# A change to a kernel

A Trainium2 kernel in Tile. Each change is traced through the code before it is run; then its result is given, and at the end why.

## The inputs

From the reference program:

~~~python
kernel_name = 'mk_seq_preln_d2_jaxref_r4_9f7fee'
~~~

The reference program's inputs, by name, type and shape:

~~~text
L0_attn_inputs: float32 [8, 1024, 256]
L0_attn_attn_mask: bool [256, 256]
L0_attn_Wq: float32 [256, 256]
L0_attn_bq: float32 [256]
L0_attn_Wk: float32 [256, 256]
L0_attn_bk: float32 [256]
L0_attn_Wv: float32 [256, 256]
L0_attn_bv: float32 [256]
L0_attn_Wo: float32 [256, 256]
L0_attn_bo: float32 [256]
L0_attn_ln1_g: float32 [256]
L0_attn_ln1_b: float32 [256]
L0_attn_W1: float32 [256, 1024]
L0_attn_b1: float32 [1024]
L0_attn_W2: float32 [1024, 256]
L0_attn_b2: float32 [256]
L0_attn_ln2_g: float32 [256]
L0_attn_ln2_b: float32 [256]
L0_ffn_w1: float32 [256, 1024]
L0_ffn_b1: float32 [1024]
L0_ffn_w2: float32 [1024, 256]
L0_ffn_b2: float32 [256]
L1_attn_W_qkv: float32 [768, 256]
L1_attn_b_qkv: float32 [768]
L1_ffn_w_gate: float32 [704, 256]
L1_ffn_w_up: float32 [704, 256]
L1_ffn_w_down: float32 [256, 704]
~~~

## The kernel

This version passes the check below.

~~~python
from contextlib import ExitStack
import concourse.bass as bass
import concourse.tile as tile
from concourse import mybir
from concourse._compat import with_exitstack
from concourse.masks import make_block_diagonal, make_identity, make_upper_triangular
F32 = mybir.dt.float32
I32 = mybir.dt.int32
AF = mybir.ActivationFunctionType
ALU = mybir.AluOpType
AX = mybir.AxisListType
P = 128
D = 256
H = 16
DH = D // H
FF = 1024
NF = FF // P
INTER = 704
QB = 16
G = 4
GT = G * P
LN_EPS = 1e-5
ATT_EPS = 1e-6
INTER_TILES = [(t * P, min(P, INTER - t * P)) for t in range((INTER + P - 1) // P)]
@with_exitstack
def block_stack_kernel(ctx: ExitStack, tc: tile.TileContext, a: dict, out: bass.AP):
    nc = tc.nc
    x_dram = a["L0_attn_inputs"]
    B, L, _ = x_dram.shape
    NCH = L // P
    NG = NCH // G
    const = ctx.enter_context(tc.tile_pool(name="const", bufs=1))
    big = ctx.enter_context(tc.tile_pool(name="big", bufs=1))
    wk = ctx.enter_context(tc.tile_pool(name="wk", bufs=2))
    sm = ctx.enter_context(tc.tile_pool(name="sm", bufs=4))
    ps = ctx.enter_context(tc.tile_pool(name="ps", bufs=6, space=bass.MemoryType.PSUM))
    pt = ctx.enter_context(tc.tile_pool(name="pt", bufs=2, space=bass.MemoryType.PSUM))
    def mm_bank():
        bank = ps.tile([P, 512], F32, tag="mm", name="mm")
        return bank
    def t256(name):
        t = wk.tile([P, D], F32, tag="t256", name=name, bufs=8)
        return t
    def t512(name):
        t = wk.tile([P, 512], F32, tag="t512", name=name, bufs=15)
        return t
    def r256(name):
        t = big.tile([P, D], F32, tag="r256", name=name, bufs=11)
        return t
    def r512(name):
        t = big.tile([P, 512], F32, tag="r512", name=name, bufs=10)
        return t
    def r1024(name):
        t = big.tile([P, G, D], F32, tag="r1024", name=name, bufs=7)
        return t
    def small(shape, name, bufs=4):
        t = sm.tile(shape, F32, tag=name, name=name, bufs=bufs)
        return t
    def load_row(name, width):
        t = const.tile([P, width], F32, tag=f"b_{name}", name=f"b_{name}")
        nc.sync.dma_start(out=t, in_=a[name].partition_broadcast(P))
        return t
    def load_tiles(name, width, kt):
        t = const.tile([P, kt, width], F32, tag=f"w_{name}", name=f"w_{name}")
        nc.sync.dma_start(out=t, in_=a[name].rearrange("(k p) n -> p k n", p=P))
        return t
    def load_cols(name, n):
        t = const.tile([P, n], F32, tag=f"c_{name}", name=f"c_{name}")
        nc.sync.dma_start(out=t, in_=a[name])
        return t
    ident = const.tile([P, P], F32, name="ident")
    make_identity(nc, ident)
    triu = const.tile([P, P], F32, name="triu")
    make_upper_triangular(nc, triu)
    ones = const.tile([P, P], F32, name="ones")
    nc.vector.memset(ones, 1.0)
    bdiag = const.tile([P, P], F32, name="bdiag")
    make_block_diagonal(nc, bdiag, DH)
    parity = const.tile([P, 2], F32, name="parity")
    nc.vector.tensor_reduce(
        parity, bdiag.rearrange("p (g e d) -> p e g d", e=2, d=DH), AX.XY, ALU.max
    )
    neghalf = const.tile([P, 1], F32, name="neghalf")
    nc.vector.memset(neghalf, -0.5)
    pos_i = const.tile([P, NCH], I32, name="pos_i")
    nc.gpsimd.iota(pos_i, pattern=[[P, NCH]], base=1, channel_multiplier=1)
    pos = const.tile([P, NCH], F32, name="pos")
    nc.vector.tensor_copy(pos, pos_i)
    rpos = const.tile([P, NCH], F32, name="rpos")
    nc.vector.reciprocal(rpos, pos)
    def load_x(s):
        tiles = []
        for g in range(NG):
            xg = r1024("xg")
            nc.sync.dma_start(
                out=xg,
                in_=x_dram[s, g * GT : (g + 1) * GT, :].rearrange("(c p) d -> p c d", p=P),
            )
            tiles.append(xg)
        return tiles
    x_next = load_x(0)
    wqkv = const.tile([P, 2, 3 * D], F32, name="wqkv")
    bqkv = const.tile([P, 3 * D], F32, name="bqkv")
    for i, n in enumerate("qkv"):
        nc.sync.dma_start(
            out=wqkv[:, :, i * D : (i + 1) * D],
            in_=a[f"L0_attn_W{n}"].rearrange("(k p) n -> p k n", p=P),
        )
        nc.sync.dma_start(
            out=bqkv[:, i * D : (i + 1) * D], in_=a[f"L0_attn_b{n}"].partition_broadcast(P)
        )
    wo = load_tiles("L0_attn_Wo", D, 2)
    bo = load_row("L0_attn_bo", D)
    ln1g, ln1b = load_row("L0_attn_ln1_g", D), load_row("L0_attn_ln1_b", D)
    w1 = load_tiles("L0_attn_W1", FF, 2)
    b1 = load_cols("L0_attn_b1", NF)
    w2 = load_tiles("L0_attn_W2", D, NF)
    b2 = load_row("L0_attn_b2", D)
    ln2g, ln2b = load_row("L0_attn_ln2_g", D), load_row("L0_attn_ln2_b", D)
    fw1 = load_tiles("L0_ffn_w1", FF, 2)
    fb1 = load_cols("L0_ffn_b1", NF)
    fw2 = load_tiles("L0_ffn_w2", D, NF)
    fb2 = load_row("L0_ffn_b2", D)
    wsm = load_tiles("L1_attn_W_qkv", 3 * D, 2)
    bsm = load_cols("L1_attn_b_qk", 4)
    bsv = load_row("L1_attn_b_v", D)
    wgT = const.tile([P, 2, INTER], F32, name="wgT")
    wuT = const.tile([P, 2, INTER], F32, name="wuT")
    wdT = const.tile([P, len(INTER_TILES), D], F32, name="wdT")
    def ln_stats(src):
        st = small([P, 6], "ln_st")
        nc.vector.bn_stats(st, src)
        mv = small([P, 2], "ln_mv")
        nc.vector.bn_aggr(mv, st)
        ve = small([P, 1], "ln_ve")
        nc.gpsimd.tensor_scalar(ve, mv[:, 1:2], LN_EPS, 1.0, ALU.add, ALU.mult)
        rstd = small([P, 1], "ln_rstd")
        nc.gpsimd.tensor_tensor(rstd, ve, neghalf, ALU.pow)
        return mv[:, 0:1], rstd
    def layernorm(dst, src):
        mean, rstd = ln_stats(src)
        nc.vector.tensor_scalar(dst, src, mean, rstd, ALU.subtract, ALU.mult)
    def layernorm_affine(dst, src, gain, shift):
        mean, rstd = ln_stats(src)
        nc.vector.scalar_tensor_tensor(src, src, mean, gain, ALU.subtract, ALU.mult)
        nc.vector.scalar_tensor_tensor(dst, src, rstd, shift, ALU.mult, ALU.add)
    def transposed(dst, srcs, copy):
        bank = pt.tile([P, 4, P], F32, tag="tr", name="tr")
        for i, src in enumerate(srcs):
            nc.tensor.transpose(bank[:, i, :], src, ident)
        copy(dst, bank[:, : len(srcs), :])
    def halves(t):
        return [t[:, 0:P], t[:, P : 2 * P]]
    def ffn(inT, wa, ba, func, wb, finish):
        hidden = []
        for f in range(NF):
            bank = mm_bank()
            for k in range(2):
                nc.tensor.matmul(
                    bank,
                    lhsT=wa[:, k, f * P : (f + 1) * P],
                    rhs=inT[:, k, :],
                    start=k == 0,
                    stop=k == 1,
                )
            hf = t512("hidden")
            nc.scalar.activation(hf, bank, func, bias=ba[:, f : f + 1])
            hidden.append(hf)
            if f % 2:
                next(weight_pieces, None)
            yield
        for c in range(G):
            bank = mm_bank()
            for f in range(NF):
                nc.tensor.matmul(
                    bank[:, :D],
                    lhsT=hidden[f][:, c * P : (c + 1) * P],
                    rhs=wb[:, f, :],
                    start=f == 0,
                    stop=f == NF - 1,
                )
            finish(c, bank[:, :D])
            yield
    def blocks(t, width):
        return t[:, :width].rearrange("p (b e) -> p b e", e=QB)
    def fp4(src, dst, rows, width, temp, ties_exact):
        nb = width // QB
        src, dst = src[:rows, :width], dst[:rows, :width]
        amax = small([P, INTER // QB], "q_amax", 2)[:rows, :nb]
        nc.vector.tensor_reduce(
            amax, blocks(src, width), AX.X, ALU.max, apply_absolute_value=True
        )
        s = small([P, INTER // QB], "q_s", 2)[:rows, :nb]
        r = small([P, INTER // QB], "q_r", 2)[:rows, :nb]
        nc.vector.tensor_scalar(s, amax, 1.0 / 6.0, None, ALU.mult)
        nc.vector.scalar_tensor_tensor(r, s, -4.0, amax, ALU.mult, ALU.add)
        nc.vector.scalar_tensor_tensor(r, s, -2.0, r, ALU.mult, ALU.add)
        nc.vector.scalar_tensor_tensor(s, r, 1.0 / 6.0, s, ALU.mult, ALU.add)
        nc.vector.tensor_scalar(s, s, 1e-12, None, ALU.max)
        mag = temp("q_mag")[:rows, :width]
        nc.scalar.activation(mag, src, AF.Abs)
        nc.scalar.activation(src, src, AF.Sign)
        lo = temp("q_lo")[:rows, :width]
        hi = temp("q_hi")[:rows, :width]
        def wide(v):
            return v.unsqueeze(2).to_broadcast([rows, nb, QB])
        if ties_exact:
            over = temp("q_over")[:rows, :width]
            def above(dst_, mid):
                nc.vector.scalar_tensor_tensor(
                    blocks(dst_, width), wide(s), mid, blocks(mag, width), ALU.mult, ALU.is_lt
                )
            def add_above(acc, mid):
                above(over, mid)
                nc.vector.tensor_tensor(acc, acc, over, ALU.add)
            above(hi, 5.0)
            nc.vector.tensor_scalar(hi, hi, 2.0, None, ALU.mult)
            above(lo, 0.25)
        else:
            rs = r
            nc.vector.reciprocal(rs, s)
            nc.vector.tensor_tensor(blocks(mag, width), blocks(mag, width), wide(rs), ALU.mult)
            def add_above(acc, mid):
                nc.vector.scalar_tensor_tensor(acc, mag, mid, acc, ALU.is_gt, ALU.add)
            nc.vector.tensor_scalar(hi, mag, 5.0, 2.0, ALU.is_gt, ALU.mult)
            nc.vector.tensor_scalar(lo, mag, 0.25, None, ALU.is_gt)
        for mid in (3.5, 2.5):
            add_above(hi, mid)
        for mid in (0.75, 1.25, 1.75):
            add_above(lo, mid)
        nc.vector.scalar_tensor_tensor(lo, hi, 2.0, lo, ALU.mult, ALU.add)
        nc.vector.tensor_scalar(s, s, 0.5, None, ALU.mult)
        nc.vector.tensor_tensor(blocks(lo, width), blocks(lo, width), wide(s), ALU.mult)
        nc.gpsimd.tensor_tensor(dst, lo, src, ALU.mult)
    def t704(name):
        t = wk.tile([P, INTER], F32, tag="t704", name=name, bufs=6)
        return t
    def fp4_weights():
        for name, dstT in (("L1_ffn_w_gate", wgT), ("L1_ffn_w_up", wuT)):
            for r0, rows in INTER_TILES:
                raw = t704("w_raw")
                nc.sync.dma_start(out=raw[:rows, :D], in_=a[name][r0 : r0 + rows, :])
                quant = t704("w_quant")
                fp4(raw, quant, rows, D, t704, True)
                bank = pt.tile([P, 4, P], F32, tag="tr", name="tr")
                for k in range(2):
                    nc.tensor.transpose(
                        bank[:, k, :rows], quant[:rows, k * P : (k + 1) * P], ident[:rows, :rows]
                    )
                nc.scalar.copy(dstT[:, :, r0 : r0 + rows], bank[:, 0:2, :rows])
                yield
        for n in range(2):
            raw = t704("w_raw")
            nc.sync.dma_start(out=raw, in_=a["L1_ffn_w_down"][n * P : (n + 1) * P, :])
            quant = t704("w_quant")
            fp4(raw, quant, P, INTER, t704, True)
            for k, (f0, rows) in enumerate(INTER_TILES):
                bank = pt.tile([P, 4, P], F32, tag="tr", name="tr")
                nc.tensor.transpose(bank[:rows, 0, :], quant[:, f0 : f0 + rows], ident)
                nc.scalar.copy(wdT[:rows, k, n * P : (n + 1) * P], bank[:rows, 0, :])
            yield
    def heads(t):
        return t.rearrange("p (h d) -> p h d", d=DH)
    def per_head(v, n=H):
        return v.unsqueeze(2).to_broadcast([P, n, DH])
    def cumulated(cur, before):
        bank = mm_bank()
        for i, cols in enumerate((slice(D, 2 * D), slice(0, D))):
            dst = bank[:, i * D : (i + 1) * D]
            nc.tensor.matmul(dst, lhsT=triu, rhs=cur[:, cols], start=True, stop=before is None)
            if before is not None:
                nc.tensor.matmul(dst, lhsT=ones, rhs=before[:, cols], start=False, stop=True)
        return bank
    def summed(before, cur):
        t = wk.tile([P, 512], F32, tag="carry", name="carry", bufs=3)
        if before is None:
            nc.gpsimd.tensor_copy(t, cur)
        else:
            nc.gpsimd.tensor_tensor(t, before, cur, ALU.add)
        return t
    def staggered(stages, n, between=None):
        for step in range(n + len(stages) - 1):
            for k in range(len(stages) - 1, -1, -1):
                if 0 <= step - k < n:
                    stages[k](step - k)
                    if between is not None:
                        between()
    weight_pieces = fp4_weights()
    for s in range(B):
        xs = x_next
        qk, v4, res = [], [], []
        for c in range(NCH):
            g, i = divmod(c, G)
            n0 = t256("n0")
            layernorm(n0, xs[g][:, i, :])
            n0T = t256("n0T").rearrange("p (k t) -> p k t", k=2)
            transposed(n0T, halves(n0), nc.scalar.copy)
            rc = r256("res0")
            nc.gpsimd.tensor_tensor(rc, n0, bo, ALU.add)
            res.append(rc)
            bank, vbank = mm_bank(), mm_bank()
            for k in range(2):
                nc.tensor.matmul(
                    bank, lhsT=n0T[:, k, :], rhs=wqkv[:, k, : 2 * D], start=k == 0, stop=k == 1
                )
            for k in range(2):
                nc.tensor.matmul(
                    vbank[:, :D],
                    lhsT=n0T[:, k, :],
                    rhs=wqkv[:, k, 2 * D :],
                    start=k == 0,
                    stop=k == 1,
                )
            qkc = r512("qk")
            nc.vector.tensor_tensor(qkc, bank, bqkv[:, : 2 * D], ALU.add)
            nc.scalar.activation(qkc, qkc, AF.Sigmoid)
            qk.append(qkc)
            if i == 0:
                vg = r1024("v4")
                v4.append(vg)
            nc.vector.tensor_tensor(v4[g][:, i, :], vbank[:, :D], bqkv[:, 2 * D :], ALU.add)
        if s + 1 < B:
            x_next = load_x(s + 1)
        groups = range(NG)
        s1 = [small([P, G, 2 * H], "s1", 2) for _ in groups]
        s2 = [small([P, G, 2 * H], "s2", 2) for _ in groups]
        r1 = [small([P, G, 2 * H], "r1", 2) for _ in groups]
        def head_sums(dst, c, cur, before):
            qke = t512("qke")
            nc.vector.tensor_scalar(qke, qk[c], ATT_EPS, None, ALU.add)
            bank = cumulated(cur, before)
            nc.vector.scalar_tensor_tensor(qke, bank, ATT_EPS, qke, ALU.add, ALU.mult)
            nc.vector.tensor_reduce(dst, heads(qke), AX.X, ALU.add)
        def over_heads(v, g, n):
            return v[:, g * G : (g + 1) * G].unsqueeze(2).to_broadcast([P, G, n])
        carry = None
        for c in range(NCH):
            head_sums(s1[c // G][:, c % G, :], c, qk[c], carry)
            carry = summed(carry, qk[c]) if c + 1 < NCH else None
        carry = None
        for g in groups:
            nc.vector.reciprocal(r1[g], s1[g])
            flow = small([P, G, 2 * H], "flow", 2)
            nc.vector.tensor_tensor(flow, r1[g], over_heads(pos, g, 2 * H), ALU.mult)
            for i in range(G):
                c = g * G + i
                w = t512("w")
                nc.vector.tensor_tensor(
                    heads(w), heads(qk[c]), per_head(flow[:, i, :], 2 * H), ALU.mult
                )
                head_sums(s2[g][:, i, :], c, w, carry)
                carry = summed(carry, w) if c + 1 < NCH else None
        oscale = []
        sum_e = None
        for g in groups:
            nc.vector.tensor_tensor(s2[g], s2[g], over_heads(rpos, g, 2 * H), ALU.mult)
            ex = small([P, G, 2 * H], "ex", 2)
            nc.vector.tensor_scalar(ex[:, :, :H], s2[g][:, :, :H], -1.0, None, ALU.mult)
            nc.vector.tensor_scalar(ex[:, :, H:], s2[g][:, :, H:], 1.0, -1.0, ALU.min, ALU.max)
            nc.scalar.activation(ex, ex, AF.Exp)
            osc = small([P, G, H], "oscale", 2)
            nc.vector.tensor_scalar(osc, ex[:, :, :H], 1.0, None, ALU.add)
            nc.vector.reciprocal(osc, osc)
            nc.vector.tensor_tensor(osc, osc, r1[g][:, :, :H], ALU.mult)
            oscale.append(osc)
            before = small([P, G, H], "before", 2)
            if sum_e is None:
                nc.gpsimd.memset(before[:, 0, :], 0.0)
            else:
                nc.gpsimd.tensor_copy(before[:, 0, :], sum_e)
            for i in range(1, G):
                nc.gpsimd.tensor_tensor(
                    before[:, i, :], before[:, i - 1, :], ex[:, i - 1, H:], ALU.add
                )
            sum_e = small([P, H], "sum_e", 2)
            nc.gpsimd.tensor_tensor(sum_e, before[:, G - 1, :], ex[:, G - 1, H:], ALU.add)
            ebank = mm_bank()[:, : G * H].rearrange("p (c h) -> p c h", h=H)
            nc.tensor.matmul(ebank, lhsT=triu, rhs=ex[:, :, H:], start=True, stop=False)
            nc.tensor.matmul(ebank, lhsT=ones, rhs=before, start=False, stop=True)
            comp = small([P, G, H], "comp", 2)
            nc.vector.reciprocal(comp, ebank)
            nc.vector.tensor_tensor(comp, comp, ex[:, :, H:], ALU.mult)
            nc.vector.tensor_tensor(comp, comp, over_heads(pos, g, H), ALU.mult)
            vh = v4[g].rearrange("p c (h d) -> p (c h) d", d=DH)
            nc.vector.tensor_tensor(
                vh, vh, per_head(comp.rearrange("p c h -> p (c h)"), G * H), ALU.mult
            )
        now = {"kv": None}
        qkTs, scored, hs, hTs, fills = {}, {}, {}, {}, []
        def score(c):
            qkT = qkTs[c] = t512("qkT").rearrange("p (k t) -> p k t", k=4)
            transposed(qkT, halves(qk[c]) + halves(qk[c][:, D:]), nc.scalar.copy)
            qz = t512("qz").rearrange("p (k e t) -> p k e t", k=2, e=2)
            for e in range(2):
                nc.vector.tensor_scalar(
                    qz[:, :, e, :], qkT[:, 0:2, :], parity[:, e : e + 1], None, ALU.mult
                )
            scored[c] = []
            for r in range(4):
                rows = slice(32 * r, 32 * r + 32)
                bank = mm_bank()
                for k in range(2):
                    nc.tensor.matmul(
                        bank[:, k * D : (k + 1) * D],
                        lhsT=qkT[rows, 2 + k, :],
                        rhs=qz[rows, k, :, :],
                        start=True,
                        stop=True,
                    )
                sc = t512("sc").rearrange("p (n t) -> p n t", n=4)
                nc.vector.tensor_tensor(
                    sc,
                    bank.rearrange("p (n t) -> p n t", n=4),
                    triu.unsqueeze(1).to_broadcast([P, 4, P]),
                    ALU.mult,
                )
                scored[c].append(sc)
        def attend(c):
            g, i = divmod(c, G)
            kv, qkT, scores = now["kv"], qkTs.pop(c), scored.pop(c)
            bank = mm_bank()
            for k in range(2):
                if kv is not None:
                    nc.tensor.matmul(
                        bank[:, k * P : (k + 1) * P],
                        lhsT=qkT[:, k, :],
                        rhs=kv[:, k, :],
                        start=True,
                        stop=False,
                        skip_group_check=True,
                    )
                for n in range(H // 2):
                    h = k * (H // 2) + n
                    r, e = divmod(n, 2)
                    nc.tensor.matmul(
                        bank[:, h * DH : (h + 1) * DH],
                        lhsT=scores[r][:, 2 * k + e, :],
                        rhs=v4[g][:, i, h * DH : (h + 1) * DH],
                        start=kv is None,
                        stop=True,
                        skip_group_check=True,
                    )
            xo = hs[c] = t256("xo")
            nc.vector.tensor_tensor(
                heads(xo), heads(bank[:, :D]), per_head(oscale[g][:, i, :]), ALU.mult
            )
            if c + 1 == NCH:
                return
            kvbank = mm_bank()
            for k in range(2):
                nc.tensor.matmul(
                    kvbank[:, k * P : (k + 1) * P],
                    lhsT=qk[c][:, D + k * P : D + (k + 1) * P],
                    rhs=v4[g][:, i, k * P : (k + 1) * P],
                    start=True,
                    stop=True,
                )
            new = t256("kv").rearrange("p (k t) -> p k t", k=2)
            nc.vector.tensor_tensor(
                new,
                kvbank[:, :D].rearrange("p (k t) -> p k t", k=2),
                bdiag.unsqueeze(1).to_broadcast([P, 2, P]),
                ALU.mult,
            )
            kept = now["kv"] = wk.tile([P, 2, P], F32, tag="kv_sum", name="kv_sum", bufs=2)
            if kv is None:
                nc.gpsimd.tensor_copy(kept, new)
            else:
                nc.gpsimd.tensor_tensor(kept, kv, new, ALU.add)
        def project(c):
            g, i = divmod(c, G)
            xoT = t256("xoT").rearrange("p (k t) -> p k t", k=2)
            transposed(xoT, halves(hs[c]), nc.scalar.copy)
            bank = mm_bank()
            for k in range(2):
                nc.tensor.matmul(
                    bank[:, :D], lhsT=xoT[:, k, :], rhs=wo[:, k, :], start=k == 0, stop=k == 1
                )
            u = t256("u")
            nc.vector.tensor_tensor(u, bank[:, :D], res[c], ALU.add)
            hs[c] = t256("h")
            layernorm_affine(hs[c], u, ln1g, ln1b)
            nc.gpsimd.tensor_tensor(res[c], hs[c], b2, ALU.add)
            nc.gpsimd.tensor_tensor(xs[g][:, i, :], xs[g][:, i, :], ln2b, ALU.add)
        def turn(c):
            g, i = divmod(c, G)
            if i == 0:
                ht = r1024("hT")
                hTs[g] = ht.rearrange("p c d -> p (c d)").rearrange("p (k t) -> p k t", k=2)
            transposed(hTs[g][:, :, i * P : (i + 1) * P], halves(hs.pop(c)), nc.scalar.copy)
            if i == G - 1:
                def finish(j, y):
                    u, xc = t256("u"), res[g * G + j]
                    nc.vector.tensor_tensor(u, y, xc, ALU.add)
                    layernorm_affine(xc, u, ln2g, xs[g][:, j, :])
                fills.append(ffn(hTs[g], w1, b1, AF.Gelu, w2, finish))
        def fill():
            while fills:
                try:
                    return next(fills[0])
                except StopIteration:
                    fills.pop(0)
        staggered([score, attend, project, turn], NCH, fill)
        while fills:
            fill()
        n2T = []
        for g in range(NG):
            nT = r1024("nT").rearrange("p c d -> p (c d)").rearrange("p (k t) -> p k t", k=2)
            for i in range(G):
                xc = res[g * G + i]
                n = t256("n")
                layernorm(n, xc)
                transposed(nT[:, :, i * P : (i + 1) * P], halves(n), nc.scalar.copy)
                nc.gpsimd.tensor_tensor(xc, xc, fb2, ALU.add)
            n2 = r1024("n2T").rearrange("p c d -> p (c d)").rearrange("p (k t) -> p k t", k=2)
            n2T.append(n2)
            def finish(i, y):
                xc = res[g * G + i]
                nc.vector.tensor_tensor(xc, y, xc, ALU.add)
                n = t256("n")
                layernorm(n, xc)
                transposed(n2[:, :, i * P : (i + 1) * P], halves(n), nc.scalar.copy)
            for _ in ffn(nT, fw1, fb1, AF.Relu, fw2, finish):
                pass
        qT = [[None] * NG for _ in range(2)]
        kT = [[None] * NG for _ in range(2)]
        vt = []
        for g in range(NG):
            for e in range(4):
                bank = mm_bank()
                for k in range(2):
                    nc.tensor.matmul(
                        bank,
                        lhsT=wsm[:, k, e * P : (e + 1) * P],
                        rhs=n2T[g][:, k, :],
                        start=k == 0,
                        stop=k == 1,
                    )
                if e < 2:
                    dst = qT[e][g] = r512("qT")
                    nc.vector.tensor_scalar(
                        dst, bank, bsm[:, e : e + 1], 1.0 / 16.0, ALU.add, ALU.mult
                    )
                else:
                    dst = kT[e - 2][g] = r512("kT")
                    nc.scalar.activation(dst, bank, AF.Identity, bias=bsm[:, e : e + 1])
            vg = r1024("vt")
            vt.append(vg)
            for i in range(G):
                bank = mm_bank()
                for k in range(2):
                    nc.tensor.matmul(
                        bank[:, :D],
                        lhsT=n2T[g][:, k, i * P : (i + 1) * P],
                        rhs=wsm[:, k, 2 * D :],
                        start=k == 0,
                        stop=k == 1,
                    )
                nc.vector.tensor_tensor(vg[:, i, :], bank[:, :D], bsv, ALU.add)
        for _ in weight_pieces:
            pass
        probs, normed, hids = {}, {}, {}
        def attention(c):
            g, i = divmod(c, G)
            mx = small([P, NG], "mx")
            banks = []
            for kb in groups:
                bank = mm_bank()
                for e in range(2):
                    nc.tensor.matmul(
                        bank,
                        lhsT=qT[e][g][:, i * P : (i + 1) * P],
                        rhs=kT[e][kb],
                        start=e == 0,
                        stop=e == 1,
                    )
                nc.vector.tensor_reduce(mx[:, kb : kb + 1], bank, AX.X, ALU.max)
                banks.append(bank)
            nmax = small([P, 1], "nmax")
            nc.vector.tensor_reduce(nmax, mx, AX.X, ALU.max, negate=True)
            sums = small([P, NG], "sums")
            probs[c] = [sums]
            for kb in groups:
                prob = t512("prob")
                nc.scalar.activation(
                    prob, banks[kb], AF.Exp, bias=nmax, accum_out=sums[:, kb : kb + 1]
                )
                probs[c].append(prob)
        def values(c):
            sums, *prob = probs.pop(c)
            probT = []
            for kb in groups:
                tp = t512("probT").rearrange("p (k t) -> p k t", k=G)
                transposed(
                    tp,
                    [prob[kb][:, j * P : (j + 1) * P] for j in range(G)],
                    nc.scalar.copy if kb % 2 else nc.vector.tensor_copy,
                )
                probT.append(tp)
            rsum = small([P, 1], "rsum")
            nc.vector.tensor_reduce(rsum, sums, AX.X, ALU.add)
            nc.vector.reciprocal(rsum, rsum)
            bank = mm_bank()
            for j in range(NCH):
                nc.tensor.matmul(
                    bank[:, :D],
                    lhsT=probT[j // G][:, j % G, :],
                    rhs=vt[j // G][:, j % G, :],
                    start=j == 0,
                    stop=j == NCH - 1,
                )
            nc.vector.scalar_tensor_tensor(res[c], bank[:, :D], rsum, res[c], ALU.mult, ALU.add)
            n = normed[c] = t256("n3")
            layernorm(n, res[c])
            fp4(n, n, P, D, t256, False)
        def gate(c):
            xqT = t256("xqT").rearrange("p (k t) -> p k t", k=2)
            transposed(xqT, halves(normed.pop(c)), nc.scalar.copy)
            hid = hids[c] = t704("hid")
            for j0 in range(0, INTER, INTER // 2):
                cols = slice(j0, j0 + INTER // 2)
                gb, ub = mm_bank()[:, : INTER // 2], mm_bank()[:, : INTER // 2]
                for bank, wT in ((gb, wgT), (ub, wuT)):
                    for k in range(2):
                        nc.tensor.matmul(
                            bank,
                            lhsT=xqT[:, k, :],
                            rhs=wT[:, k, cols],
                            start=k == 0,
                            stop=k == 1,
                        )
                nc.scalar.activation(hid[:, cols], gb, AF.Silu)
                nc.vector.tensor_tensor(hid[:, cols], hid[:, cols], ub, ALU.mult)
            fp4(hid, hid, P, INTER, t704, False)
        def down(c):
            hid = hids.pop(c)
            hqT = [t512("hqT").rearrange("p (k t) -> p k t", k=4) for _ in range(2)]
            transposed(hqT[0], [hid[:, f0 : f0 + P] for f0, _ in INTER_TILES[:4]], nc.scalar.copy)
            bank = pt.tile([P, 4, P], F32, tag="tr", name="tr")
            for k, (f0, rows) in enumerate(INTER_TILES[4:]):
                nc.tensor.transpose(bank[:rows, k, :], hid[:, f0 : f0 + rows], ident)
                nc.scalar.copy(hqT[1][:rows, k, :], bank[:rows, k, :])
            bank = mm_bank()
            for k, (f0, rows) in enumerate(INTER_TILES):
                nc.tensor.matmul(
                    bank[:, :D],
                    lhsT=hqT[k // 4][:rows, k % 4, :],
                    rhs=wdT[:rows, k, :],
                    start=k == 0,
                    stop=k == len(INTER_TILES) - 1,
                )
            y = t256("y")
            nc.vector.tensor_tensor(y, bank[:, :D], res[c], ALU.add)
            nc.sync.dma_start(out=out[s, c * P : (c + 1) * P, :], in_=y)
        staggered([attention, values, gate, down], NCH)
def layout(inputs):
    import numpy as np
    a = {
        k: np.ascontiguousarray(v)
        for k, v in inputs.items()
        if k not in ("L0_attn_attn_mask", "L1_attn_W_qkv", "L1_attn_b_qkv")
    }
    for name in ("L0_attn_b1", "L0_ffn_b1"):
        a[name] = np.ascontiguousarray(a[name].reshape(NF, P).T)
    w, b = np.asarray(inputs["L1_attn_W_qkv"]), np.asarray(inputs["L1_attn_b_qkv"])
    a["L1_attn_W_qkv"] = np.ascontiguousarray(w.T)
    a["L1_attn_b_qk"] = np.ascontiguousarray(b[: 2 * D].reshape(4, P).T)
    a["L1_attn_b_v"] = np.ascontiguousarray(b[2 * D :])
    return a
def program(arrays):
    import concourse.bacc as bacc
    nc = bacc.Bacc("TRN2", target_bir_lowering=False, num_devices=1)
    args = {
        n: nc.dram_tensor(f"in_{n}_dram", v.shape, mybir.dt.from_np(v.dtype), kind="ExternalInput").ap()
        for n, v in arrays.items()
    }
    out = nc.dram_tensor("out_0_dram", arrays["L0_attn_inputs"].shape, F32, kind="ExternalOutput").ap()
    with tile.TileContext(nc) as tc:
        block_stack_kernel(tc, args, out)
    return nc
def kernel(**inputs):
    from concourse.bass_utils import run_bass_kernel_spmd
    arrays = layout(inputs)
    nc = program(arrays)
    r = run_bass_kernel_spmd(nc, [{f"in_{n}_dram": v for n, v in arrays.items()}], core_ids=[0])
    return r.results[0]["out_0_dram"]
~~~

## The check

Each version is built for the chip and then run in the instruction-level simulator with its race detector on. The run must end, and the outputs must be finite and agree with the reference within bounds. A version can fail by a data race, a semaphore race, a deadlock, NaN or inf, wrong values, a read of memory that it has not written, or a refusal by the build. The simulator fills memory that was never written with NaN and refuses most reads of bytes that still belong to an earlier tile. Tile gives a tile its slot at its first write; tiles of one tag take their slots in the order in which the code first writes them, while other ready work may be reordered; a deadlock over slots is found when the kernel is built. The race detector takes semaphore waits and drains, with what follows from them, as order. Queue order serves between TensorE's matmuls and transposes, except in the row-tile case below; on another engine it does not order a compute instruction's write after an earlier compute instruction's read, whatever the distance. It also counts as data races, when nothing orders them, two engines on one PSUM bank and 32-partition quadrant, reads included; two matmuls from different row tiles of one tiling mode into one bank and quadrant; and two Pool instructions in which different Q7 cores both read or both write the same 16 partitions, the cores being counted from each operand's start partition. A wait on an engine's compute instruction covers its earlier compute instructions. Most reads of SBUF or PSUM bytes last written under another tensor's name are refused, padding included.

## Change 1, to the kernel above

~~~diff
--- before.py
+++ after.py
@@ -6,6 +6,7 @@
 from concourse.masks import make_block_diagonal, make_identity, make_upper_triangular
 F32 = mybir.dt.float32
 I32 = mybir.dt.int32
+BF16 = mybir.dt.bfloat16
 AF = mybir.ActivationFunctionType
 ALU = mybir.AluOpType
 AX = mybir.AxisListType
@@ -132,10 +133,8 @@
         nc.vector.bn_stats(st, src)
         mv = small([P, 2], "ln_mv")
         nc.vector.bn_aggr(mv, st)
-        ve = small([P, 1], "ln_ve")
-        nc.gpsimd.tensor_scalar(ve, mv[:, 1:2], LN_EPS, 1.0, ALU.add, ALU.mult)
         rstd = small([P, 1], "ln_rstd")
-        nc.gpsimd.tensor_tensor(rstd, ve, neghalf, ALU.pow)
+        nc.gpsimd.scalar_tensor_tensor(rstd, mv[:, 1:2], LN_EPS, neghalf, ALU.add, ALU.pow)
         return mv[:, 0:1], rstd
     def layernorm(dst, src):
         mean, rstd = ln_stats(src)
@@ -183,7 +182,9 @@
             yield
     def blocks(t, width):
         return t[:, :width].rearrange("p (b e) -> p b e", e=QB)
-    def fp4(src, dst, rows, width, temp, ties_exact):
+    def wide(v, rows, nb):
+        return v.unsqueeze(2).to_broadcast([rows, nb, QB])
+    def fp4_exact(src, dst, rows, width, temp):
         nb = width // QB
         src, dst = src[:rows, :width], dst[:rows, :width]
         amax = small([P, INTER // QB], "q_amax", 2)[:rows, :nb]
@@ -202,38 +203,47 @@
         nc.scalar.activation(src, src, AF.Sign)
         lo = temp("q_lo")[:rows, :width]
         hi = temp("q_hi")[:rows, :width]
-        def wide(v):
-            return v.unsqueeze(2).to_broadcast([rows, nb, QB])
-        if ties_exact:
-            over = temp("q_over")[:rows, :width]
-            def above(dst_, mid):
-                nc.vector.scalar_tensor_tensor(
-                    blocks(dst_, width), wide(s), mid, blocks(mag, width), ALU.mult, ALU.is_lt
-                )
-            def add_above(acc, mid):
-                above(over, mid)
-                nc.vector.tensor_tensor(acc, acc, over, ALU.add)
-            above(hi, 5.0)
-            nc.vector.tensor_scalar(hi, hi, 2.0, None, ALU.mult)
-            above(lo, 0.25)
-        else:
-            rs = r
-            nc.vector.reciprocal(rs, s)
-            nc.vector.tensor_tensor(blocks(mag, width), blocks(mag, width), wide(rs), ALU.mult)
-            def add_above(acc, mid):
-                nc.vector.scalar_tensor_tensor(acc, mag, mid, acc, ALU.is_gt, ALU.add)
-            nc.vector.tensor_scalar(hi, mag, 5.0, 2.0, ALU.is_gt, ALU.mult)
-            nc.vector.tensor_scalar(lo, mag, 0.25, None, ALU.is_gt)
+        over = temp("q_over")[:rows, :width]
+        def above(dst_, mid):
+            nc.vector.scalar_tensor_tensor(
+                blocks(dst_, width), wide(s, rows, nb), mid, blocks(mag, width), ALU.mult, ALU.is_lt
+            )
+        def add_above(acc, mid):
+            above(over, mid)
+            nc.vector.tensor_tensor(acc, acc, over, ALU.add)
+        above(hi, 5.0)
+        nc.vector.tensor_scalar(hi, hi, 2.0, None, ALU.mult)
+        above(lo, 0.25)
         for mid in (3.5, 2.5):
             add_above(hi, mid)
         for mid in (0.75, 1.25, 1.75):
             add_above(lo, mid)
         nc.vector.scalar_tensor_tensor(lo, hi, 2.0, lo, ALU.mult, ALU.add)
         nc.vector.tensor_scalar(s, s, 0.5, None, ALU.mult)
-        nc.vector.tensor_tensor(blocks(lo, width), blocks(lo, width), wide(s), ALU.mult)
+        nc.vector.tensor_tensor(blocks(lo, width), blocks(lo, width), wide(s, rows, nb), ALU.mult)
         nc.gpsimd.tensor_tensor(dst, lo, src, ALU.mult)
+    def fp4(src, width):
+        nb = width // QB
+        src = src[:, :width]
+        amax = small([P, INTER // QB], "x_amax", 2)[:, :nb]
+        nc.vector.tensor_reduce(
+            amax, blocks(src, width), AX.X, ALU.max, apply_absolute_value=True
+        )
+        sc = small([P, INTER // QB], "x_s", 2)[:, :nb]
+        nc.vector.tensor_scalar(sc, amax, 1.0 / 6.0, 1e-12, ALU.mult, ALU.max)
+        rc = small([P, INTER // QB], "x_r", 2)[:, :nb]
+        nc.vector.reciprocal(rc, sc)
+        nc.vector.scalar_tensor_tensor(
+            blocks(src, width), blocks(src, width), 1.0 - 2.0**-23, wide(rc, P, nb), ALU.mult, ALU.mult
+        )
+        c = wk.tile([P, INTER], BF16, tag="q_c", name="q_c", bufs=2)[:, :width]
+        nc.scalar.activation(c, src, AF.Square, scale=(2.0**22 / 6.0) ** 0.5)
+        nc.vector.tensor_scalar(c, c, 2.0**22 * 4.0 / 3.0, None, ALU.add)
+        nc.vector.tensor_tensor(src, src, c, ALU.add)
+        nc.vector.tensor_tensor(src, src, c, ALU.subtract)
+        nc.vector.tensor_tensor(blocks(src, width), blocks(src, width), wide(sc, P, nb), ALU.mult)
     def t704(name):
-        t = wk.tile([P, INTER], F32, tag="t704", name=name, bufs=6)
+        t = wk.tile([P, INTER], F32, tag="t704", name=name, bufs=5)
         return t
     def fp4_weights():
         for name, dstT in (("L1_ffn_w_gate", wgT), ("L1_ffn_w_up", wuT)):
@@ -241,7 +251,7 @@
                 raw = t704("w_raw")
                 nc.sync.dma_start(out=raw[:rows, :D], in_=a[name][r0 : r0 + rows, :])
                 quant = t704("w_quant")
-                fp4(raw, quant, rows, D, t704, True)
+                fp4_exact(raw, quant, rows, D, t704)
                 bank = pt.tile([P, 4, P], F32, tag="tr", name="tr")
                 for k in range(2):
                     nc.tensor.transpose(
@@ -253,7 +263,7 @@
             raw = t704("w_raw")
             nc.sync.dma_start(out=raw, in_=a["L1_ffn_w_down"][n * P : (n + 1) * P, :])
             quant = t704("w_quant")
-            fp4(raw, quant, P, INTER, t704, True)
+            fp4_exact(raw, quant, P, INTER, t704)
             for k, (f0, rows) in enumerate(INTER_TILES):
                 bank = pt.tile([P, 4, P], F32, tag="tr", name="tr")
                 nc.tensor.transpose(bank[:rows, 0, :], quant[:, f0 : f0 + rows], ident)
@@ -612,7 +622,7 @@
             nc.vector.scalar_tensor_tensor(res[c], bank[:, :D], rsum, res[c], ALU.mult, ALU.add)
             n = normed[c] = t256("n3")
             layernorm(n, res[c])
-            fp4(n, n, P, D, t256, False)
+            fp4(n, D)
         def gate(c):
             xqT = t256("xqT").rearrange("p (k t) -> p k t", k=2)
             transposed(xqT, halves(normed.pop(c)), nc.scalar.copy)
@@ -631,7 +641,7 @@
                         )
                 nc.scalar.activation(hid[:, cols], gb, AF.Silu)
                 nc.vector.tensor_tensor(hid[:, cols], hid[:, cols], ub, ALU.mult)
-            fp4(hid, hid, P, INTER, t704, False)
+            fp4(hid, INTER)
         def down(c):
             hid = hids.pop(c)
             hqT = [t512("hqT").rearrange("p (k t) -> p k t", k=4) for _ in range(2)]
~~~

### Trace

1. Hunks in order.
 - A `BF16` name is added.
 - `ln_stats` loses tag `ln_ve` and merges two Pool instructions into one `nc.gpsimd.scalar_tensor_tensor` that writes `rstd`.
 - `wide` moves out and takes `rows, nb`; `fp4` becomes `fp4_exact`, keeping only the `ties_exact` branch.
 - A new `fp4(src, width)` works in place, with tags `x_amax`, `x_s`, `x_r` (two slots each) and bf16 tag `q_c` (two slots).
 - `t704` goes from 6 slots to 5.
 - Two weight call sites use `fp4_exact`; `values` calls `fp4(n, D)`; `gate` calls `fp4(hid, INTER)`.

2. `ln_stats`: does the merged instruction compute the same value from written bytes? It is `(mv[:, 1:2] + LN_EPS) pow neghalf`, that is (var + 1e-5)^-0.5, as before. `mv` is written by `bn_aggr` and `neghalf` by the memset at the start. All three operands are [128,1] fp32 in SBUF, so the Pool PSUM ban is not touched. Whether Pool takes this two-op form with `pow` second is not stated by the Trainium skill; both operators were already used on Pool here. The former Pool-to-Pool handoff through `ve` is gone, and Tile still draws the DVE→Pool and Pool→DVE edges around the single instruction. A small uncertainty over legality stays.

3. `fp4_exact` with 5 slots of `t704`: do six tiles deadlock? First writes for one piece come in this order: raw (DMA), mag (Abs), hi (`above(hi, 5.0)`), lo (`above(lo, 0.25)`), over (`add_above(hi, 3.5)`), quant (final Pool multiply). The `t704("w_quant")` call comes early but takes no slot. When quant is written, mag was last read by the 1.75 comparison, over by the add after it, and hi by `scalar_tensor_tensor(lo, hi, 2.0, lo, ...)`. Three slots are free while raw and lo are live, so quant finds one.

4. Next piece: quant1 is held until its transposes. Raw2, mag2, hi2 and lo2 fill the other four slots, and over2 waits for quant1's release. The transposes of quant1 are earlier in the code and need only a `tr` bank, freed by a ScalarE copy or, in other phases, a copy that does not depend on over2. First writes of the tag follow code order, so raw2 cannot take quant1's slot. The middle pieces repeat this, and the last down piece (width 704) has the same six tiles. No cycle forms.

5. `t704` in the last phase: `for _ in weight_pieces: pass` runs before `gate`. Each `hid` lives from `gate(c)` to `down(c)`; `down` is emitted before the next `gate` in a step, so one or two are live out of 5. The new `fp4` takes no other `t704` or `t256`. This closes.

6. Space. The slots 11 (`r256`) and 10 (`r512`) with 8 `res` and 8 `qk` fit NCH = 8, NG = 2. With padding to 32 bytes:
 - const: 2208 for small matrices and vectors, 6144+3072 for wqkv/bqkv, 2048+1024+2048 for wo, bo, ln1, then 8192+32+8192+1024+2048, then 8192+32+8192+1024, then 6144+32+1024, then 5632+5632+6144 = 78080.
 - big: 11264+20480+28672 = 60416.
 - wk before: 8192+30720+16896+6144+2048 = 64000. After: t704 loses 2816 and `q_c` adds 2×1408 = 2816, so 64000 again.
 - sm before: ln tags 512, q tags 1152, five [4,32] tags 5120, three [4,16] tags 1536, sum_e 128, four small tags 512 = 8960. After: +3×384 − 128 = 9984.
 Total 212480, against 208 KiB = 212992 (the Trainium skill gives about 208 KiB after the descriptor scratch). It fits with a few hundred bytes left. The margin is narrow, and the exact limit is only approximately given.

7. New `fp4` operands. `c` is bf16 in SBUF, written by ScalarE Square and then DVE `tensor_scalar` in place. DVE reads fp32 `src` with bf16 `c` and computes in fp32 internally. No PSUM write is involved, so the 4-byte write rule does not apply. All operands start at partition 0, so no quadrant mismatch. `tensor_reduce` outputs fp32, so no low-precision accumulation exists.

8. Arithmetic. With q = x·(1−2^-23)·rc in about [-6, 6], Square with scale sqrt(2^22/6) gives q²·2^22/6; adding 2^22·4/3 gives c = 2^22(q²/6 + 4/3).
 - q = 0: 1.333·2^22, ulp 0.5.
 - |q| = 2: 2·2^22 = 2^23, ulp 1.
 - |q| = 4: 4·2^22 = 2^24, ulp 2.
 - |q| = 6: 7.33·2^22, below 2^25.
 So `src + c - c` rounds onto steps 0.5, 1 and 2, exactly the set 0, .5, 1, 1.5, 2, 3, 4, 6.

9. Does bf16 rounding of c break this? bf16 keeps 8 significant bits, so c is a multiple of 2^15 or more and lies on every grid; the second operation is exact. A wrong binade is possible only near |q| = 2 (about 1.98 to 2.02) or 4 (about 3.97 to 4.03), even with the square's own bf16 error. There both grids round to 2 or 4. Thresholds 1.75, 2.5, 3.5 and 5 lie far from it. For negative q just at c = 2^23, the sum drops to the finer grid and still gives -2.

10. Ties: plain even rounding would send 0.75 to 1, where the old strict `is_gt` gave 0.5. The factor 1−2^-23 moves a tie towards zero, so it gives 0.5 again. The scale loses the old residual correction, an error of an ulp or so, able to flip only elements within that distance of a threshold. That is rare, and the old branch also used an inexact reciprocal.

11. Zero block: amax 0 gives sc = 1e-12, rc = 1e12, q = 0, result 0, finite. Coverage: `hid` has both 352-column halves written before the 704-column read; for D, only the first 256 columns of `q_c` are written and read. Rewriting `src` after ScalarE read it is a cross-engine write-after-read, which Tile orders from tile access history.

12. Weighing: no race, stale read or cycle was found, and the rounding holds over its range. The riskiest new access is the bf16 `c` in `tensor_tensor(src, src, c, ALU.add)`, closed by c being a multiple of 2^15 in the right binade. What remains is a possible build refusal over the narrow margin or the Pool form. The forecast is a pass.

Verdict before the run: it passes the check (chance of passing: 80 in 100).

### Result

The version was refused by the build.

~~~text
ValueError: I-156: Engine Pool is invalid for TensorScalarPtr instruction. Must be DVE. A scalar_tensor_tensor runs only on the Vector engine (DVE), and the compiler refuses the program. Use nc.vector.scalar_tensor_tensor
  line 689, in program: block_stack_kernel(tc, args, out)
  line 305, in block_stack_kernel: layernorm(n0, xs[g][:, i, :])
  line 140, in layernorm: mean, rstd = ln_stats(src)
  line 137, in ln_stats: nc.gpsimd.scalar_tensor_tensor(rstd, mv[:, 1:2], LN_EPS, neghalf, ALU.add, ALU.pow)
~~~

## Trying a fix

The message refuses the instruction built at line 137, `nc.gpsimd.scalar_tensor_tensor(rstd, mv[:, 1:2], LN_EPS, neghalf, ALU.add, ALU.pow)`: this form runs only on DVE, not on Pool. Line 305 is the first `layernorm(n0, xs[g][:, i, :])`, and line 140 its call of `ln_stats`. The first normalisation therefore stops the build, before any of the new `fp4` is emitted. Change 1 set this off by merging the Pool `tensor_scalar` and `tensor_tensor`. `layernorm_affine` reaches the same line through `ln_stats`; every other printed `scalar_tensor_tensor` is on `nc.vector`. A repair has to compute (var + LN_EPS)^-0.5 in forms that the engine takes. Moving the merged form to DVE would meet the message, but would rest on `pow` in a DVE form nowhere used in the kernel. The two separate Pool forms have already passed, with the same rounding, so only the faulty merge is undone.

~~~diff
--- before.py
+++ after.py
@@ -135,5 +135,7 @@
         nc.vector.bn_aggr(mv, st)
         rstd = small([P, 1], "ln_rstd")
-        nc.gpsimd.scalar_tensor_tensor(rstd, mv[:, 1:2], LN_EPS, neghalf, ALU.add, ALU.pow)
+        ve = small([P, 1], "ln_ve")
+        nc.gpsimd.tensor_scalar(ve, mv[:, 1:2], LN_EPS, 1.0, ALU.add, ALU.mult)
+        nc.gpsimd.tensor_tensor(rstd, ve, neghalf, ALU.pow)
         return mv[:, 0:1], rstd
     def layernorm(dst, src):
~~~

Both Pool forms passed in the kernel before the change, so the refusal should go. Tag `ln_ve` returns with four padded 32-byte slots: the trace's total rises from 212480 to 212608 bytes, still under the limit of about 208 KiB. The refusal hid the new `fp4`, whose bf16 `c` beside fp32 `src`, looser scale and five `t704` slots have not been run. The rounding steps and the slot order hold on recount, so a pass is likely. Chance of passing: 84 in 100.

The patched version passed the check.

The pass confirms that the Pool merge was the only fault that the check found, and that the new `fp4` and the five `t704` slots pass beside it; no hunk was tested alone, and the patched version was not run on a chip. The patch cures the fault by removing the refused instruction, adds no more order than the kernel had before, and gives up the merge in `ln_stats`. No other printed line needs the same mending.

## Why change 1 failed

The build checks the pair of kind and engine: a `scalar_tensor_tensor` is accepted on the Vector engine alone, and on Pool it is refused whatever ALU operators it carries. The rule comes from the build's message. Before the change, `ln_stats` met it by giving Pool a `tensor_scalar` and then a `tensor_tensor`, with `ve` between them.

On a chip. The build refuses this version, so no program exists and nothing reaches a chip.

The trace in hindsight. Step 2 went wrong. It left legality open, then leaned on "both operators were already used on Pool here". The old lines used `add`, `mult` and `pow` on Pool inside `tensor_scalar` and `tensor_tensor` only. A look through the kernel would have raised the doubt: each `scalar_tensor_tensor` there is on `nc.vector`, while the direct `nc.gpsimd` calls are `tensor_scalar`, `tensor_tensor`, `tensor_copy`, `memset` and `iota`. That is evidence and no proof; the message gives the rule. Step 12 carried the doubt along and still forecast a pass.

Step 9 holds: just below |q| = 4 the two bf16 roundings move the binade edge by at most about 0.012 in q, inside the 3.97 to 4.03 that it states, and 3.5 and 5 stay clear. The patched version keeps the new `fp4` and the five `t704` slots. With `ln_ve` back, step 6's margin shrinks by 128 bytes, and the build still accepted it.

To carry over. When a change moves work into an instruction kind not yet used on that engine in the kernel, check the pair of instruction and engine, not the ALU operators alone: a `scalar_tensor_tensor` on `nc.gpsimd` is refused by the build.
